# Prologue rebalanced: bias split and selector build on GpSimd, quantised-operand evacuation on VectorE, FFN steps moved ahead of the last input projection

A Trainium2 kernel in raw Bass, reviewed for correctness before it was run.

## The reference

~~~python
import numpy as np
import jax
import jax.numpy as jnp
def _softmax(x, axis=-1):
    return jax.nn.softmax(x, axis=axis)
def _gelu(x):
    return jax.nn.gelu(x, approximate=True)
def _silu(x):
    return jax.nn.silu(x)
def _sigmoid(x):
    return jax.nn.sigmoid(x)
def _layernorm(x, axis=-1, eps=1e-05):
    m = jnp.mean(x, axis=axis, keepdims=True)
    v = jnp.var(x, axis=axis, keepdims=True)
    return (x - m) / jnp.sqrt(v + eps)
def _scatter_add(tgt, idx, src, axis=0):
    return tgt.at[idx].add(src)
def _segment_sum(src, seg, n):
    return jax.ops.segment_sum(src, seg, n)
kernel_name = 'mk_recurrent_d1_jaxref_r8_dfaeb2'
def setup_inputs(seed: int=0):
    np.random.seed(seed)
    _w = jnp.asarray
    def _L0_attn_setup():
        import jax, jax.numpy as jnp
        import numpy as np
        from jax import lax
        D_MODEL, D_STATE, D_CONV, EXPAND = (128, 16, 4, 2)
        D_INNER = D_MODEL * EXPAND
        BATCH, SEQ = (4, 256)
        def _mamba_forward(x, W_in, conv_w, conv_b, W_x, W_dt, b_dt, A_log, D, W_out):
            batch, seq_len, _ = x.shape
            xz = x @ W_in
            x_in, z = jnp.split(xz, 2, axis=-1)
            x_c = lax.conv_general_dilated(x_in.transpose(0, 2, 1), conv_w, window_strides=(1,), padding=[(D_CONV - 1, 0)], feature_group_count=D_INNER, dimension_numbers=('NCH', 'OIH', 'NCH')) + conv_b[None, :, None]
            x_conv = jax.nn.silu(x_c.transpose(0, 2, 1))
            A = -jnp.exp(A_log)
            Bm, Cm = jnp.split(x_conv @ W_x, 2, axis=-1)
            dt = jax.nn.softplus(x_conv @ W_dt + b_dt)
            def step(h, ins):
                u_t, dt_t, B_t, C_t = ins
                dA = jnp.exp(dt_t[:, :, None] * A)
                h = dA * h + (dt_t * u_t)[:, :, None] * B_t[:, None, :]
                y_t = jnp.einsum('bdn,bn->bd', h, C_t)
                return (h, y_t)
            h0 = jnp.zeros((batch, D_INNER, D_STATE), dtype=x.dtype)
            xs = (x_conv.transpose(1, 0, 2), dt.transpose(1, 0, 2), Bm.transpose(1, 0, 2), Cm.transpose(1, 0, 2))
            _, ys = lax.scan(step, h0, xs)
            y = ys.transpose(1, 0, 2)
            y = y + x_conv * D
            y = y * jax.nn.silu(z)
            return y @ W_out
        key = jax.random.key(seed)
        ks = jax.random.split(key, 9)
        s = lambda fan_in: 1.0 / np.sqrt(fan_in)
        return {'x': jax.random.normal(ks[0], (BATCH, SEQ, D_MODEL), dtype=jnp.float32), 'W_in': jax.random.normal(ks[1], (D_MODEL, 2 * D_INNER), dtype=jnp.float32) * s(D_MODEL), 'conv_w': jax.random.normal(ks[2], (D_INNER, 1, D_CONV), dtype=jnp.float32) * s(D_CONV), 'conv_b': jax.random.normal(ks[3], (D_INNER,), dtype=jnp.float32) * 0.01, 'W_x': jax.random.normal(ks[4], (D_INNER, 2 * D_STATE), dtype=jnp.float32) * s(D_INNER), 'W_dt': jax.random.normal(ks[5], (D_INNER, D_INNER), dtype=jnp.float32) * s(D_INNER), 'b_dt': jax.random.normal(ks[6], (D_INNER,), dtype=jnp.float32) * 0.01, 'A_log': jnp.log(jnp.arange(1, D_STATE + 1, dtype=jnp.float32)), 'D': jnp.ones((D_INNER,), dtype=jnp.float32), 'W_out': jax.random.normal(ks[7], (D_INNER, D_MODEL), dtype=jnp.float32) * s(D_INNER)}
    _L0_attn_in = _L0_attn_setup()
    def _L0_ffn_setup():
        import jax, jax.numpy as jnp
        import numpy as np
        B, S, N_EMBD = (4, 512, 128)
        HIDDEN = 4 * N_EMBD
        M_BITS_FC = 3
        M_BITS_PROJ = 3
        BLOCK_K = 32
        def block_quant(v, m_bits, bk):
            *lead, K = v.shape
            vb = v.reshape(*lead, K // bk, bk)
            amax = jnp.max(jnp.abs(vb), axis=-1, keepdims=True)
            tiny = jnp.asarray(2.0 ** (-126), v.dtype)
            e = jnp.floor(jnp.log2(jnp.maximum(amax, tiny)))
            scale = jnp.exp2(e - m_bits)
            q = jnp.round(vb / scale) * scale
            q = vb + jax.lax.stop_gradient(q - vb)
            return q.reshape(v.shape)
        def lowprec_linear(x, w, b, m_bits, bk):
            xq = block_quant(x, m_bits, bk)
            wq = block_quant(w, m_bits, bk)
            return jnp.einsum('bsk,nk->bsn', xq, wq) + b
        key = jax.random.key(seed)
        k0, k1, k2 = jax.random.split(key, 3)
        x = jax.random.normal(k0, (B, S, N_EMBD), jnp.float32)
        w_fc = jax.random.normal(k1, (HIDDEN, N_EMBD), jnp.float32) * (1.0 / np.sqrt(N_EMBD))
        b_fc = jnp.zeros((HIDDEN,), jnp.float32)
        w_proj = jax.random.normal(k2, (N_EMBD, HIDDEN), jnp.float32) * (1.0 / np.sqrt(HIDDEN))
        b_proj = jnp.zeros((N_EMBD,), jnp.float32)
        return {'x': x, 'w_fc': w_fc, 'b_fc': b_fc, 'w_proj': w_proj, 'b_proj': b_proj}
    _L0_ffn_in = _L0_ffn_setup()
    _d = {'L0_attn_x': _L0_attn_in['x'], 'L0_attn_W_in': _L0_attn_in['W_in'], 'L0_attn_conv_w': _L0_attn_in['conv_w'], 'L0_attn_conv_b': _L0_attn_in['conv_b'], 'L0_attn_W_x': _L0_attn_in['W_x'], 'L0_attn_W_dt': _L0_attn_in['W_dt'], 'L0_attn_b_dt': _L0_attn_in['b_dt'], 'L0_attn_A_log': _L0_attn_in['A_log'], 'L0_attn_D': _L0_attn_in['D'], 'L0_attn_W_out': _L0_attn_in['W_out'], 'L0_ffn_w_fc': _L0_ffn_in['w_fc'], 'L0_ffn_b_fc': _L0_ffn_in['b_fc'], 'L0_ffn_w_proj': _L0_ffn_in['w_proj'], 'L0_ffn_b_proj': _L0_ffn_in['b_proj']}
    _x0 = _d['L0_attn_x']
    _d['L0_attn_x'] = jax.random.normal(jax.random.fold_in(jax.random.key(seed), 1), (4, 512, 128), dtype=_x0.dtype)
    del _x0
    return _d
def reference(L0_attn_x, L0_attn_W_in, L0_attn_conv_w, L0_attn_conv_b, L0_attn_W_x, L0_attn_W_dt, L0_attn_b_dt, L0_attn_A_log, L0_attn_D, L0_attn_W_out, L0_ffn_w_fc, L0_ffn_b_fc, L0_ffn_w_proj, L0_ffn_b_proj):
    def _L0_attn_ref(x, W_in, conv_w, conv_b, W_x, W_dt, b_dt, A_log, D, W_out):
        import jax, jax.numpy as jnp
        import numpy as np
        from jax import lax
        D_MODEL, D_STATE, D_CONV, EXPAND = (128, 16, 4, 2)
        D_INNER = D_MODEL * EXPAND
        BATCH, SEQ = (4, 256)
        def _mamba_forward(x, W_in, conv_w, conv_b, W_x, W_dt, b_dt, A_log, D, W_out):
            batch, seq_len, _ = x.shape
            xz = x @ W_in
            x_in, z = jnp.split(xz, 2, axis=-1)
            x_c = lax.conv_general_dilated(x_in.transpose(0, 2, 1), conv_w, window_strides=(1,), padding=[(D_CONV - 1, 0)], feature_group_count=D_INNER, dimension_numbers=('NCH', 'OIH', 'NCH')) + conv_b[None, :, None]
            x_conv = jax.nn.silu(x_c.transpose(0, 2, 1))
            A = -jnp.exp(A_log)
            Bm, Cm = jnp.split(x_conv @ W_x, 2, axis=-1)
            dt = jax.nn.softplus(x_conv @ W_dt + b_dt)
            def step(h, ins):
                u_t, dt_t, B_t, C_t = ins
                dA = jnp.exp(dt_t[:, :, None] * A)
                h = dA * h + (dt_t * u_t)[:, :, None] * B_t[:, None, :]
                y_t = jnp.einsum('bdn,bn->bd', h, C_t)
                return (h, y_t)
            h0 = jnp.zeros((batch, D_INNER, D_STATE), dtype=x.dtype)
            xs = (x_conv.transpose(1, 0, 2), dt.transpose(1, 0, 2), Bm.transpose(1, 0, 2), Cm.transpose(1, 0, 2))
            _, ys = lax.scan(step, h0, xs)
            y = ys.transpose(1, 0, 2)
            y = y + x_conv * D
            y = y * jax.nn.silu(z)
            return y @ W_out
        return _mamba_forward(x, W_in, conv_w, conv_b, W_x, W_dt, b_dt, A_log, D, W_out)
    def _L0_ffn_ref(x, w_fc, b_fc, w_proj, b_proj):
        import jax, jax.numpy as jnp
        import numpy as np
        B, S, N_EMBD = (4, 512, 128)
        HIDDEN = 4 * N_EMBD
        M_BITS_FC = 3
        M_BITS_PROJ = 3
        BLOCK_K = 32
        def block_quant(v, m_bits, bk):
            *lead, K = v.shape
            vb = v.reshape(*lead, K // bk, bk)
            amax = jnp.max(jnp.abs(vb), axis=-1, keepdims=True)
            tiny = jnp.asarray(2.0 ** (-126), v.dtype)
            e = jnp.floor(jnp.log2(jnp.maximum(amax, tiny)))
            scale = jnp.exp2(e - m_bits)
            q = jnp.round(vb / scale) * scale
            q = vb + jax.lax.stop_gradient(q - vb)
            return q.reshape(v.shape)
        def lowprec_linear(x, w, b, m_bits, bk):
            xq = block_quant(x, m_bits, bk)
            wq = block_quant(w, m_bits, bk)
            return jnp.einsum('bsk,nk->bsn', xq, wq) + b
        h = lowprec_linear(x, w_fc, b_fc, M_BITS_FC, BLOCK_K)
        h = jax.nn.gelu(h, approximate=False)
        return lowprec_linear(h, w_proj, b_proj, M_BITS_PROJ, BLOCK_K)
    x = L0_attn_x
    xn = _layernorm(x, axis=-1)
    s = _L0_attn_ref(xn, L0_attn_W_in, L0_attn_conv_w, L0_attn_conv_b, L0_attn_W_x, L0_attn_W_dt, L0_attn_b_dt, L0_attn_A_log, L0_attn_D, L0_attn_W_out)
    g = _silu(_L0_ffn_ref(xn, L0_ffn_w_fc, L0_ffn_b_fc, L0_ffn_w_proj, L0_ffn_b_proj))
    x = x + s * g
    return x
_drawn_inputs = setup_inputs
def setup_inputs(seed=0):
    import zlib
    import numpy as np
    out = dict(_drawn_inputs(seed))
    spreads = {'L0_attn_D': (1.0, 0.569), 'L0_ffn_b_fc': (0.0, 0.1), 'L0_ffn_b_proj': (0.0, 0.1)}
    factors = {'L0_attn_conv_b': 8.0, 'L0_attn_b_dt': 40.79}
    for name, (base, spread) in spreads.items():
        noise = np.random.default_rng([zlib.crc32(name.encode()), seed]).standard_normal(out[name].shape)
        drawn = base * np.exp(spread * noise) if base else spread * noise
        out[name] = jnp.asarray(drawn.astype(out[name].dtype))
    for name, factor in factors.items():
        out[name] = (out[name] * factor).astype(out[name].dtype)
    return out
~~~

## The kernel before

This version passed the check below.

Parts that the change does not touch are left out, as marked.

~~~python
import concourse.bass as bass
from concourse import mybir
from contextlib import ExitStack
def mamba_gated_ffn_kernel(
    nc: bass.Bass,
    x: bass.AP,
    W_in: bass.AP,
    conv_w: bass.AP,
    conv_b: bass.AP,
    W_x: bass.AP,
    W_dt: bass.AP,
    b_dt: bass.AP,
    A_log: bass.AP,
    D: bass.AP,
    W_out: bass.AP,
    w_fc: bass.AP,
    b_fc: bass.AP,
    w_proj: bass.AP,
    b_proj: bass.AP,
    out: bass.AP,
):
    f32 = mybir.dt.float32
    i32 = mybir.dt.int32
    bf16 = mybir.dt.bfloat16
    ALU = mybir.AluOpType
    ACT = mybir.ActivationFunctionType
    AXX = mybir.AxisListType.X
    P = 128
    B, S, DM = x.shape
    DI = W_dt.shape[0]
    NH = DI // P
    NS = A_log.shape[0]
    TAPS = conv_w.shape[2]
    PAD = TAPS - 1
    HID = w_fc.shape[0]
    KC = HID // P
    TB = S // P
    NB = B * TB
    QB = 32
    M_BITS = 3
    MAGIC = 1.5 * 2.0 ** (23 - M_BITS)
    EXP_MASK = 0x7F800000
    SIGN_OFF = 0x7FFFFFFF
    TINY = 2.0 ** -126
    EPS = 1e-5
    SPLIT = 3
    R = 2 * NS
# ... lines 48 to 50 left out
    with ctx:
        def sb(name, shape, dt=f32):
            return ctx.enter_context(nc.sbuf_tensor(name, shape, dt))
        def sem(name):
            return ctx.enter_context(nc.semaphore(name))
# ... lines 56 to 58 left out
        cb = sb("cb", [P, NH])
        wx3 = sb("wx3", [P, NH, SPLIT, R])
        wdt = sb("wdt", [P, NH, DI])
        bdt = sb("bdt", [P, NH])
# ... lines 63 to 65 left out
        dskip = sb("dskip", [P, NH])
        diagd = sb("diagd", [P, NH, P])
        wout = sb("wout", [P, NH, DM])
        wfc = sb("wfc", [P, KC, DM])
        wpj = sb("wpj", [P, HID])
        wam = sb("wam", [P, 2 * HID // QB])
        wmg = sb("wmg", [P, 2 * HID // QB])
        wq = sb("wq", [P, 2, HID], bf16)
        wqT = sb("wqT", [P, 2, HID], bf16)
        bias = sb("bias", [SPLIT, HID + DM])
        bhi = sb("bhi", [SPLIT, 2, HID + DM], bf16)
        bres = sb("bres", [SPLIT, 2, HID + DM])
        later = sb("later", [SPLIT, 2])
        bsp = sb("bsp", [SPLIT, HID + DM], bf16)
        ones3 = sb("ones3", [SPLIT, P], bf16)
        ident = sb("ident", [P, P])
        identb = sb("identb", [P, P], bf16)
        sel = sb("sel", [SPLIT * R, R, P], bf16)
        xt = sb("xt", [P, NB, DM])
        xn = sb("xn", [P, NB, DM])
        stat = sb("stat", [P, NB, 6])
        mv = sb("mv", [P, NB, 2])
        std = sb("std", [P, NB])
        rstd = sb("rstd", [P, NB])
        eps = sb("eps", [P, 2])
        xam = sb("xam", [P, NB * DM // QB])
        xmg = sb("xmg", [P, NB * DM // QB])
        turned = sb("turned", [P, B * (PAD + S) + NB * DM])
        xqs = turned[:, B * (PAD + S):].bitcast(bf16).rearrange("p (a k m) -> p a k m", a=2, k=NB)
        xq, xqT = xqs[:, 0, :, :], xqs[:, 1, :, :]
        xnTb = turned[:, 0:B * (PAD + S)].rearrange("p (b s) -> p b s", b=B)
        xc = sb("xc", [P, NH, B, S])
# ... lines 98 to 101 left out
        bct = sb("bct", [2 * R, S])
        parts = sb("parts", [SPLIT * R, B, S], bf16)
        hf = sb("hf", [P, 2, TB, HID])
        ham = sb("ham", [P, 2, TB * HID // QB])
        hmg = sb("hmg", [P, 2, TB * HID // QB])
        hq = sb("hq", [P, 2, TB, HID], bf16)
# ... lines 108 to 111 left out
        RB, RH, RC = 4, 4, 4
# ... lines 113 to 117 left out
            "p (b h s) -> p b h s", b=B - 1, h=NH)
        yg = sb("yg", [P, NH, S])
        ps = ctx.enter_context(nc.psum_tensor("ps", [P, 8, S], f32))
        ld_x = [sem(f"ld_x{b}") for b in range(B)]
        ld_in = sem("ld_in")
        ld_w = sem("ld_w")
        s_id = sem("s_id")
        s_ident = sem("s_ident")
        s_sel = sem("s_sel")
        s_wk = sem("s_wk")
        s_wm = sem("s_wm")
        s_hm = sem("s_hm")
        s_dtu = sem("s_dtu")
        s_dbu = sem("s_dbu")
        s_v = sem("s_v")
        s_var = sem("s_var")
        s_xn = sem("s_xn")
        s_xmg = sem("s_xmg")
        s_xq = sem("s_xq")
        s_wmg = sem("s_wmg")
        s_wq = sem("s_wq")
        s_bsp = sem("s_bsp")
        s_aneg = sem("s_aneg")
        s_diag = sem("s_diag")
        s_pad = sem("s_pad")
        s_conv = sem("s_conv")
        s_parts = sem("s_parts")
        s_abs = sem("s_abs")
        s_dt = sem("s_dt")
        s_hmg = sem("s_hmg")
        s_hq = sem("s_hq")
        s_scan = sem("s_scan")
        s_hc = sem("s_hc")
        s_yfree = sem("s_yfree")
# ... lines 152 to 156 left out
        s_std = sem("s_std")
        s_tev = sem("s_tev")
        s_u = sem("s_u")
        s_mev = sem("s_mev")
# ... lines 161 to 168 left out
        s_da = sem("s_da")
        s_tps = sem("s_tps")
        s_mps = sem("s_mps")
        s_vps = sem("s_vps")
# ... lines 173 to 179 left out
        T_BANK, M_BANK, BC_BANK, V_BANK, G_BANK = (0, 1), (2, 3, 4), (5, 1, 5, 4), (6, 7), 0
        DA_BANK, BB_BANK, CB_BANK, Y_BANK, O_BANK = 0, 3, (4, 5), 6, 2
        LAST_BANK = (O_BANK, CB_BANK[0])
        CREDIT_SCAN, CREDIT_B, CREDIT_SUM = NH * RB, RB, NH * RC
        CREDIT_DA = CREDIT_SCAN - NH + 1
        LEAD, LEAD_COPY = 5, 2
        GATE_AT, PROJ_AT, FINAL_AT, ADD_AT = 1, 3, 9, 13
        SKIP_AT = 9
        SILU_AT, STEPS_AT = 15, 13
        BACK_AT = 0
        BACK_LAG = 5
        T_W, T_XQ = B, B + 2
        M_STEPS = ["in0", "in1", "in2", "in3", "fc0", "fc1", "fc2", "fc3"]
        V_STEPS = ["dt0", "dt1", "dt2", "hq0", "dt3", "hq1", "hq2", "hq3"]
        BACK = 2
        BACK_STEPS = [(b, j) for b in range(BACK, B) for j in range(NH + 1)]
        M_SLOTS, V_SLOTS = 2 * NH, NH
        assert M_SLOTS == TB and V_SLOTS == TB * KC // 8
        def in_part(b, i):
            return (i + NH) % M_SLOTS if b == 0 else i
        def m_slot(step, j):
            return M_SLOTS * M_STEPS.index(step) + j
        def v_slot(step, j):
            return V_SLOTS * V_STEPS.index(step) + j
        def conv_done(b, k, j):
            return ((b - 1) * TAPS + k) * NH + j + 1
        def back_step(n):
            k, off = divmod(n - BACK_AT, 2)
            return BACK_STEPS[k] if off == 0 and 0 <= k < len(BACK_STEPS) else None
        def tbank(i):
            return ps[:, T_BANK[i % 2], :]
        def mbank(i):
# ... lines 212 to 221 left out
        IN_LOADS = [
# ... lines 223 to 227 left out
        W_LOADS = [
# ... lines 229 to 238 left out
        IN_LOADED, LOADED = 16 * len(IN_LOADS), 16 * len(W_LOADS)
        @block.sync
        def _(sp):
            with nc.allow_non_contiguous_dma(reason="per-channel vectors, one element per partition"):
                sp.dma_start(xt[:, 0:TB, :], x_v[0]).then_inc(ld_x[0], 16)
                for dst, src in IN_LOADS:
                    sp.dma_start(dst, src).then_inc(ld_in, 16)
                for b in range(1, B):
                    sp.dma_start(xt[:, b * TB:(b + 1) * TB, :], x_v[b]).then_inc(ld_x[b], 16)
                for dst, src in W_LOADS:
                    sp.dma_start(dst, src).then_inc(ld_w, 16)
            for b in range(B - 1):
                sp.wait_ge(s_res, b + 1)
# ... lines 252 to 259 left out
        def _(pool):
            pool.memset(ident[:, :], 0.0).then_inc(s_id, 1)
            pool.memset(ones3[:, :], 1.0).then_inc(s_id, 1)
            pool.wait_ge(s_id, 1)
            pool.affine_select(out=ident[:, :], in_=ident[:, :], compare_op=ALU.not_equal, fill=1.0, base=0,
                               pattern=[[-1, P]], channel_multiplier=1).then_inc(s_ident, 1)
            pool.wait_ge(s_ident, 1)
            pool.tensor_copy(identb[:, :], ident[:, :]).then_inc(s_ident, 1)
            pool.wait_ge(ld_in, IN_LOADED)
            pool.tensor_tensor(wk[:, :, :], win[:, 0:DI].unsqueeze(1).broadcast_to([P, TAPS, DI]),
                               cw.rearrange("p (d k) -> p k d", k=TAPS), ALU.mult).then_inc(s_wk, 1)
            pool.wait_ge(s_wmg, 1)
            pool.tensor_tensor(blocks(wtmp[:, 0:HID]), blocks(flat(wfc[:, :, :])), spread(wmg[:, 0:HID // QB]),
                               ALU.add).then_inc(s_wm, 1)
            pool.tensor_tensor(blocks(wtmp[:, HID:2 * HID]), blocks(wpj[:, :]), spread(wmg[:, HID // QB:]),
                               ALU.add).then_inc(s_wm, 1)
            pool.memset(sel[:, :, :], 0.0).then_inc(s_id, 1)
            pool.wait_ge(s_id, 3)
            for k in range(SPLIT):
                pool.affine_select(out=sel[:, :, :], in_=sel[:, :, :], compare_op=ALU.not_equal, fill=1.0,
                                   base=-R * k, pattern=[[-1, R], [0, P]], channel_multiplier=1).then_inc(s_sel, 1)
                pool.wait_ge(s_sel, k + 1)
            for b in range(B):
                pool.wait_ge(s_hmg, b + 1)
                pool.tensor_tensor(blocks(flat(hf[:, b % 2, :, :])), blocks(flat(hf[:, b % 2, :, :])), spread(hmg[:, b % 2, :]),
                                   ALU.add).then_inc(s_hm, 1)
                if b == 0:
                    pool.wait_ge(s_wk, 1)
                if b >= 2:
                    pool.wait_ge(s_vps, v_slot(f"hq{b - 2}", V_SLOTS - 1) + 1)
                pool.wait_ge(s_hm, b + 1)
                pool.tensor_tensor(blocks(flat(hq[:, b % 2, :, :])), blocks(flat(hf[:, b % 2, :, :])),
                                   spread(hmg[:, b % 2, :]), ALU.subtract).then_inc(s_hq, 1)
            def dbu_unit(b, n, unit, ready):
                pool.wait_ge(s_dtu, ready)
                pool.wait_ge(s_bsb, unit)
                pool.tensor_tensor(dbu[:, n % RB, :].rearrange("p (h s) -> p h s", h=NH), dtu[:, :, b, :],
                                   bsb[:, n % RB, :].unsqueeze(1).broadcast_to([P, NH, S]),
                                   ALU.mult).then_inc(s_dbu, 1)
            for n in range(NS):
                dbu_unit(0, n, n + 1, 1)
            with pool.Fori(1, B) as b:
                for n in range(NS):
                    dbu_unit(b, n, pool.snap(pool.to_reg(b * NS + (n + 1))), B)
                    if n == ADD_AT:
                        last_og = pool.snap(pool.to_reg(b))
                        rows = bass.ds((b - 1) * TB, TB)
                        pool.wait_ge(s_sel, SPLIT)
                        pool.wait_ge(s_og, last_og)
                        pool.tensor_tensor(xt[:, rows, :], xt[:, rows, :], g[:, rows, :], ALU.add).then_inc(s_res, 1)
        @block.scalar
        def _(act):
            act.wait_ge(s_pad, 2)
            act.activation(eps[:, 1:2], eps[:, 0:1], ACT.Sqrt).then_inc(s_std, 1)
            def deviation(b):
                act.wait_ge(s_var, b + 1)
                act.activation(std[:, b * TB:(b + 1) * TB], mv[:, b * TB:(b + 1) * TB, 1], ACT.Sqrt,
                               bias=eps[:, 0:1]).then_inc(s_std, 1)
            def t_out(i, dst, src):
                act.wait_ge(s_tps, i + 1)
                act.activation(dst, src, ACT.Copy).then_inc(s_tev, 1)
            def x_out(b):
                t_out(b, xnTb[:, b, PAD:PAD + S], tbank(b))
            def silus(b):
                for at in range(2 * NH):
                    i, j = m_slot(f"in{b}", at), in_part(b, at)
# ... lines 326 to 328 left out
                    elif j < NH:
                        act.activation(xc[:, j, b, :], mbank(i), ACT.Silu, bias=cb[:, j:j + 1]).then_inc(s_mev, 1)
                    else:
                        act.activation(sz[:, j - NH, b, :], mbank(i), ACT.Silu).then_inc(s_mev, 1)
            def conv_silu(b):
                for j in range(NH):
                    act.wait_ge(s_conv, conv_done(b, TAPS - 1, j))
                    act.activation(xc[:, j, b, :], xc[:, j, b, :], ACT.Silu, bias=cb[:, j:j + 1]).then_inc(s_u, 1)
            def gelus(b):
                if b >= 2:
# ... lines 339 to 350 left out
            def g_out(b):
                act.wait_ge(s_gps, b + 1)
                act.activation(g[:, b * TB:(b + 1) * TB, :],
                               ps[:, G_BANK if b < BACK else O_BANK, :].rearrange("p (a c) -> p a c", c=DM),
                               ACT.Copy).then_inc(s_gev, 1)
            def bc_out(b):
                act.wait_ge(s_bcps, b + 1)
                act.activation(parts[:, b, :], ps[0:SPLIT * R, BC_BANK[b], :], ACT.Copy).then_inc(s_hi, 1)
            def dt_out(b):
                for j in range(NH):
                    i = v_slot(f"dt{b}", j)
                    act.wait_ge(s_vps, i + 1)
                    act.activation(spv[:, j, b, :], vbank(i), ACT.Identity, bias=bdt[:, j:j + 1]).then_inc(s_vev, 1)
            def sp_exp(b):
                act.wait_ge(s_abs, b + 1)
                act.activation(dts[:, :, b, :], dts[:, :, b, :], ACT.Exp, scale=-1.0).then_inc(s_spe, 1)
            def sp_ln(b):
                act.wait_ge(s_spe, b + 1)
                act.activation(dts[:, :, b, :], dts[:, :, b, :], ACT.Ln, bias=1.0).then_inc(s_ln, 1)
            def silu_ffn():
                act.wait_ge(s_gev, B)
# ... lines 372 to 375 left out
            deviation(0)
            x_out(0)
            deviation(1)
            x_out(1)
            deviation(2)
            deviation(3)
            act.wait_ge(ld_in, IN_LOADED)
            silus(0)
            x_out(2)
            silus(1)
            x_out(3)
            silus(2)
            silus(3)
            for k in range(2):
                t_out(T_W + k, wqT[:, k, :], tbank(T_W + k).bitcast(bf16)[:, 0:HID])
            for b in range(B):
                t_out(T_XQ + b, xqT[:, b * TB:(b + 1) * TB, :],
                      tbank(T_XQ + b).bitcast(bf16)[:, 0:S].rearrange("p (a c) -> p a c", c=P))
            conv_silu(1)
            gelus(0)
            gelus(1)
            act.wait_ge(ld_w, LOADED)
            dt_out(0)
            bc_out(0)
            conv_silu(2)
            conv_silu(3)
            dt_out(1)
            gelus(2)
            dt_out(2)
            gelus(3)
            for j in range(V_SLOTS):
                hq_out(0, j)
            bc_out(1)
            dt_out(3)
            act.activation(aexp[:, :], alog[:, :], ACT.Exp).then_inc(s_aexp, 1)
            sp_exp(0)
            g_out(0)
            sp_exp(1)
            sp_exp(2)
            for j in range(V_SLOTS):
                hq_out(1, j)
            sp_exp(3)
            sp_ln(0)
            bc_out(2)
            g_out(1)
            sp_ln(1)
            b_copy(0, 0)
            sp_ln(2)
            bc_out(3)
            b_copy(1, 1)
            sp_ln(3)
# ... lines 427 to 452 left out
            batch(B - 1, True, False)
        @block.vector
        def _(v):
            chain = [0]
            def link(ins):
                chain[0] += 1
                ins.then_inc(s_v, 1)
            def linked():
                v.wait_ge(s_v, chain[0])
            v.memset(xnTb[:, :, 0:PAD], 0.0).then_inc(s_pad, 1)
            v.memset(xin[:, :, :, 0:PAD], 0.0)
            v.memset(eps[:, 0:1], EPS).then_inc(s_pad, 1)
            def stats(b):
                v.wait_ge(ld_x[b], 16)
                for k in range(b * TB, (b + 1) * TB):
                    link(v.bn_stats(stat[:, k, :], xt[:, k, :]))
                linked()
                for k in range(b * TB, (b + 1) * TB):
                    last = v.bn_aggr(mv[:, k, :], stat[:, k, :])
                last.then_inc(s_var, 1)
            def normalise(b):
                v.wait_ge(s_std, b + 2)
                link(v.reciprocal(rstd[:, b * TB:(b + 1) * TB], std[:, b * TB:(b + 1) * TB]))
                v.wait_ge(s_var, b + 1)
                linked()
                for k in range(b * TB, (b + 1) * TB):
                    v.tensor_scalar(xn[:, k, :], xt[:, k, :], mv[:, k, 0:1], rstd[:, k:k + 1],
                                    ALU.subtract, ALU.mult).then_inc(s_xn, 1)
            for b in range(B):
                stats(b)
                normalise(b)
            def exponent(am, mg, done):
                link(v.tensor_scalar(am.bitcast(i32), am.bitcast(i32), EXP_MASK, None, ALU.bitwise_and))
                linked()
                v.tensor_scalar(mg, am, TINY, MAGIC, ALU.max, ALU.mult).then_inc(done, 1)
            v.wait_ge(ld_w, LOADED)
            link(v.tensor_reduce(wam[:, 0:HID // QB], blocks(flat(wfc[:, :, :])), AXX, ALU.max,
                                 apply_absolute_value=True))
            link(v.tensor_reduce(wam[:, HID // QB:], blocks(wpj[:, :]), AXX, ALU.max, apply_absolute_value=True))
            linked()
            exponent(wam[:, :], wmg[:, :], s_wmg)
            v.wait_ge(s_xn, NB)
            link(v.tensor_reduce(xam[:, :], blocks(flat(xn[:, :, :])), AXX, ALU.max, apply_absolute_value=True))
            linked()
            exponent(xam[:, :], xmg[:, :], s_xmg)
            v.wait_ge(s_xmg, 1)
            link(v.tensor_tensor(blocks(flat(hf[:, 0, :, :])), blocks(flat(xn[:, :, :])), spread(xmg[:, :]), ALU.add))
            linked()
            v.tensor_tensor(blocks(flat(xq)), blocks(flat(hf[:, 0, :, :])), spread(xmg[:, :]), ALU.subtract).then_inc(s_xq, 1)
            v.wait_ge(s_wm, 2)
            v.wait_ge(s_wmg, 1)
            for k in range(2):
                v.tensor_tensor(blocks(wq[:, k, :]), blocks(wtmp[:, k * HID:(k + 1) * HID]),
                                spread(wmg[:, k * (HID // QB):(k + 1) * (HID // QB)]),
                                ALU.subtract).then_inc(s_wq, 1)
            v.wait_ge(s_ident, 1)
            link(v.tensor_scalar(later[:, 0:1], ident[0:SPLIT, 0:1], 1.0, None, ALU.subtract))
            link(v.tensor_scalar(later[:, 1:2], ident[0:SPLIT, 2:3], -1.0, None, ALU.mult))
            res = bias
            for k in range(SPLIT - 1):
                link(v.tensor_copy(bhi[:, k, :], res[:, :] if k == 0 else res))
                linked()
                link(v.scalar_tensor_tensor(bres[:, k, :], bhi[:, k, :], later[:, k:k + 1],
                                            res[:, :] if k == 0 else res, ALU.mult, ALU.add))
                linked()
                res = bres[:, k, :]
            v.tensor_copy(bsp[:, :], res).then_inc(s_bsp, 1)
            def conv(b):
                for k in range(TAPS):
                    for j in range(NH):
                        src = xin[:, b - 1, j, k:k + S]
                        if k == 0:
                            v.wait_ge(s_mev, m_slot(f"in{b}", j) + 1)
                            ins = v.tensor_scalar(xc[:, j, b, :], src, taps[:, j, 0:1], None, ALU.mult)
                        else:
                            v.wait_ge(s_conv, conv_done(b, k - 1, j))
                            ins = v.scalar_tensor_tensor(xc[:, j, b, :], src, taps[:, j, k:k + 1], xc[:, j, b, :],
                                                         ALU.mult, ALU.add)
                        ins.then_inc(s_conv, 1)
            for k in range(NH):
                diag = v.tensor_scalar(diagd[:, k, :], ident[:, :], dskip[:, k:k + 1], None, ALU.mult)
            diag.then_inc(s_diag, 1)
            def hidden_exponents(b):
                v.wait_ge(s_mev, m_slot(f"fc{b}", TB - 1) + 1)
                link(v.tensor_reduce(ham[:, b % 2, :], blocks(flat(hf[:, b % 2, :, :])), AXX, ALU.max,
                                     apply_absolute_value=True))
                if b >= 2:
# ... lines 540 to 542 left out
            def split(b):
                v.wait_ge(s_hi, b + 1)
                link(v.tensor_tensor(bct[:, :], ps[0:2 * R, BC_BANK[b], :], parts[0:2 * R, b, :], ALU.subtract))
                linked()
                link(v.tensor_copy(parts[0:2 * R, b, :], bct[:, :]))
                linked()
                link(v.tensor_tensor(bct[0:R, :], bct[0:R, :], parts[0:R, b, :], ALU.subtract))
                linked()
                v.tensor_copy(parts[0:R, b, :], bct[0:R, :]).then_inc(s_parts, 1)
            def magnitude(b):
                v.wait_ge(s_vev, v_slot(f"dt{b}", NH - 1) + 1)
                v.tensor_scalar(dts[:, :, b, :].bitcast(i32), spv[:, :, b, :].bitcast(i32), SIGN_OFF, None,
                                ALU.bitwise_and).then_inc(s_abs, 1)
            def time_steps(b):
                v.wait_ge(s_ln, b + 1)
                v.scalar_tensor_tensor(dts[:, :, b, :], spv[:, :, b, :], 0.0, dts[:, :, b, :],
                                       ALU.max, ALU.add).then_inc(s_dt, 1)
                v.wait_ge(s_dt, b + 1)
                v.tensor_tensor(dtu[:, :, b, :], dts[:, :, b, :], xc[:, :, b, :], ALU.mult).then_inc(s_dtu, 1)
            conv(1)
            conv(2)
            hidden_exponents(0)
            conv(3)
            hidden_exponents(1)
            magnitude(0)
            split(0)
            magnitude(1)
            hidden_exponents(2)
            magnitude(2)
            hidden_exponents(3)
            v.wait_ge(s_parts, 1)
            split(1)
            magnitude(3)
            v.wait_ge(s_aexp, 1)
            v.tensor_scalar(aneg[:, :], aexp[:, :], -1.0, None, ALU.mult).then_inc(s_aneg, 1)
            time_steps(0)
            v.wait_ge(s_parts, 2)
# ... lines 580 to 587 left out
            split(B - 1)
            v.wait_ge(s_mev, M_SLOTS * len(M_STEPS))
            def scan_counts(b, n):
                counts = [b * NS + (n - RH + 1), b * NS + (n + 1 + CREDIT_B)] + [
                    b * (NH * NS) + (NH * n + j + 1) for j in range(NH)]
                return counts if isinstance(b, int) else [v.snap(v.to_reg(c)) for c in counts]
            def scans(n, counts, slot_used):
# ... lines 595 to 597 left out
                for j in range(NH):
                    v.wait_ge(s_da, counts[2 + j])
                    v.tensor_tensor_scan(hb[:, n % RH, j * S:(j + 1) * S], ps[:, DA_BANK + j, :],
                                         dbu[:, n % RB, j * S:(j + 1) * S],
                                         0.0, ALU.mult, ALU.add).then_inc(s_scan, 1)
            def product(b, n):
                v.wait_ge(s_cps, b * NS + n + 1)
                v.wait_ge(s_scan, b * (NH * NS) + NH * (n + 1) + CREDIT_SCAN)
                v.wait_ge(s_sum, b * (NH * NS) + NH * (n + 1))
                v.tensor_tensor(hc[:, n % RC, :].rearrange("p (h s) -> p h s", h=NH),
                                hb[:, n % RH, :].rearrange("p (h s) -> p h s", h=NH),
                                ps[:, CB_BANK[n % 2], :].unsqueeze(1).broadcast_to([P, NH, S]),
                                ALU.mult).then_inc(s_hc, 1)
            def gate(b):
                v.wait_ge(s_sum, (b + 1) * (NH * NS) + CREDIT_SUM)
                for j in range(NH):
                    v.tensor_tensor(yg[:, j, :], sz[:, j, b, :], ps[:, Y_BANK + j, :], ALU.mult).then_inc(s_yfree, 1)
            def final(b):
                v.wait_ge(s_g, 1)
                v.wait_ge(s_ops, b * TB + TB)
                gb = g[:, bass.ds(b * TB, TB), :]
                v.tensor_tensor(gb, gb, ps[:, O_BANK, :].rearrange("p (a c) -> p a c", c=DM),
                                ALU.mult).then_inc(s_og, 1)
            def finish():
                n, b = NS - 1, B - 1
# ... lines 623 to 625 left out
                for j in range(NH):
                    v.tensor_tensor(hc[:, n % RC, j * S:(j + 1) * S], hb[:, n % RH, j * S:(j + 1) * S],
                                    ps[:, CB_BANK[n % 2], :], ALU.mult).then_inc(s_last, 1)
                for j in range(NH):
                    v.wait_ge(s_sum, B * NH * NS + CREDIT_SUM - (NH - 1 - j))
                    v.tensor_tensor(yg[:, j, :], sz[:, j, b, :], ps[:, Y_BANK + j, :], ALU.mult).then_inc(s_yfree, 1)
                rows = [slice(b * TB + part * (TB // 2), b * TB + (part + 1) * (TB // 2)) for part in range(2)]
                for part in range(2):
                    v.wait_ge(s_ops, b * TB + (part + 1) * (TB // 2))
                    v.tensor_tensor(g[:, rows[part], :], g[:, rows[part], :],
                                    ps[:, LAST_BANK[part], 0:S // 2].rearrange("p (a c) -> p a c", c=DM),
                                    ALU.mult).then_inc(s_ogl, 1)
                for part in range(2):
                    v.wait_ge(s_ogl, part + 1)
                    v.tensor_tensor(xt[:, rows[part], :], xt[:, rows[part], :], g[:, rows[part], :],
                                    ALU.add).then_inc(s_rest, 1)
            def batch(b, first):
                counts = scan_counts(b, 0)
# ... lines 644 to 664 left out
        def _(pe):
            def x_turn(b):
                pe.wait_ge(s_xn, TB * (b + 1))
                if b >= 2:
                    pe.wait_ge(s_tev, b - 1)
                for k in range(TB):
                    mm = pe.transpose(tbank(b)[:, k * P:(k + 1) * P], xn[:, b * TB + k, :], ident[:, :])
                mm.then_inc(s_tps, 1)
            def m_free(i):
                if i >= len(M_BANK):
                    pe.wait_ge(s_mev, i - len(M_BANK) + 1)
            def v_free(i):
                if i >= len(V_BANK):
                    pe.wait_ge(s_vev, i - len(V_BANK) + 1)
            def in_proj(b):
                pe.wait_ge(s_tev, b + 1)
                for at in range(2 * NH):
                    i, j = m_slot(f"in{b}", at), in_part(b, at)
                    m_free(i)
                    if j < NH and b == 0:
                        if j == 0:
                            pe.wait_ge(s_wk, 1)
                        for k in range(TAPS):
                            mm = pe.matmul(mbank(i), wk[:, k, j * P:(j + 1) * P], xnTb[:, b, k:k + S],
                                           start=(k == 0), stop=(k == TAPS - 1))
                    else:
                        mm = pe.matmul(mbank(i), win[:, j * P:(j + 1) * P], xnTb[:, b, PAD:PAD + S],
                                       start=True, stop=True)
                    mm.then_inc(s_mps, 1)
            def turn(i, srcs):
                pe.wait_ge(s_tev, i - 1)
                dst = tbank(i).bitcast(bf16)
                for k, src in enumerate(srcs):
                    mm = pe.transpose(dst[:, k * P:(k + 1) * P], src, identb[:, :])
                mm.then_inc(s_tps, 1)
            def fc(b):
                pe.wait_ge(s_tev, T_XQ + b + 1)
                for j in range(TB):
                    i = m_slot(f"fc{b}", j)
                    m_free(i)
                    pe.matmul(mbank(i), ones3[:, :], bsp[:, 0:HID], start=True, stop=False)
                    pe.matmul(mbank(i), xqT[:, b * TB + j, :], wqT[:, 0, :], start=False,
                              stop=True).then_inc(s_mps, 1)
            def hq_turn(b, j):
                pe.wait_ge(s_hq, b + 1)
                i = v_slot(f"hq{b}", j)
                if b < BACK:
                    v_free(i)
                    dst = vbank(i).bitcast(bf16)
                else:
                    pe.wait_ge(s_vev, i)
                    pe.wait_ge(s_gev, b)
                    dst = ps[:, O_BANK, :].bitcast(bf16)
                for a in range(2):
                    for c in range(KC):
                        o = (a * KC + c) * P
                        mm = pe.transpose(dst[:, o:o + P], hq[:, b % 2, 2 * j + a, c * P:(c + 1) * P], identb[:, :])
                mm.then_inc(s_vps, 1)
            def proj(b):
                pe.wait_ge(s_vev, v_slot(f"hq{b}", V_SLOTS - 1) + 1)
                if b >= 1:
                    pe.wait_ge(s_gev, b)
                else:
                    pe.wait_ge(s_tev, T_XQ + B)
                for t in range(TB):
                    dst = ps[:, G_BANK if b < BACK else O_BANK, t * DM:(t + 1) * DM]
                    pe.matmul(dst, ones3[:, :], bsp[:, HID:HID + DM], start=True, stop=False)
                    for c in range(KC):
                        mm = pe.matmul(dst, hqT[:, t, c, :], wqT[:, 1, c * P:(c + 1) * P],
                                       start=False, stop=(c == KC - 1))
                mm.then_inc(s_gps, 1)
            def u_ready(b):
                if b >= 1:
                    pe.wait_ge(s_u, NH * b)
                else:
                    pe.wait_ge(s_mev, m_slot(f"in{b}", 2 * NH - 1) + 1)
            def bc(b):
                u_ready(b)
                if b >= 2:
                    pe.wait_ge(s_parts, b - 1)
                for k in range(NH):
                    mm = pe.matmul(ps[0:SPLIT * R, BC_BANK[b], :], wx3[:, k, :, :].rearrange("p a r -> p (a r)"),
                                   xc[:, k, b, :], start=(k == 0), stop=(k == NH - 1))
                mm.then_inc(s_bcps, 1)
            def dt(b):
                u_ready(b)
                for j in range(NH):
                    i = v_slot(f"dt{b}", j)
                    v_free(i)
                    for k in range(NH):
                        mm = pe.matmul(vbank(i), wdt[:, k, j * P:(j + 1) * P], xc[:, k, b, :],
                                       start=(k == 0), stop=(k == NH - 1))
                    mm.then_inc(s_vps, 1)
            def spread_b(b, n):
                pe.matmul(ps[:, BB_BANK, :], sel[:, n, :], parts[:, b, :], start=True, stop=True).then_inc(s_bps, 1)
            pe.wait_ge(s_ident, 2)
            x_turn(0)
            x_turn(1)
            pe.wait_ge(ld_in, IN_LOADED)
            in_proj(0)
            x_turn(2)
            in_proj(1)
            x_turn(3)
            in_proj(2)
            in_proj(3)
            for k in range(2):
                pe.wait_ge(s_wq, k + 1)
                turn(T_W + k, [wq[:, k, c * P:(c + 1) * P] for c in range(KC)])
            pe.wait_ge(s_xq, 1)
            for b in range(B):
                turn(T_XQ + b, [xq[:, b * TB + k, :] for k in range(TB)])
            pe.wait_ge(s_bsp, 1)
            pe.wait_ge(s_id, 2)
            fc(0)
            fc(1)
            dt(0)
            bc(0)
            dt(1)
            fc(2)
            dt(2)
            fc(3)
            for j in range(V_SLOTS):
                hq_turn(0, j)
            bc(1)
            dt(3)
            proj(0)
            for j in range(V_SLOTS):
                hq_turn(1, j)
            bc(2)
            proj(1)
            pe.wait_ge(s_mev, M_SLOTS * len(M_STEPS))
            pe.wait_ge(s_parts, 1)
            pe.wait_ge(s_sel, SPLIT)
            spread_b(0, 0)
            bc(3)
            pe.wait_ge(s_bsb, 1)
            spread_b(0, 1)
            def spread_c(b, n):
                pe.matmul(ps[:, CB_BANK[n % 2], :], sel[:, NS + n, :], parts[:, b, :],
                          start=True, stop=True).then_inc(s_cps, 1)
            def skip(b, j, part):
                t = slice(part * (S // 2), (part + 1) * (S // 2))
                pe.matmul(ps[:, Y_BANK + j, t], diagd[:, j, :], xc[:, j, b, t], start=False, stop=False,
                          skip_group_check=True)
            def add_up(n, j):
                pe.matmul(ps[:, Y_BANK + j, :], ident[:, :], hc[:, n % RC, j * S:(j + 1) * S],
                          start=(n == 0), stop=(n == NS - 1), skip_group_check=True).then_inc(s_sum, 1)
            def out_proj(b, t):
                pe.wait_ge(s_yfree, (b + 2) * NH)
                for k in range(NH):
                    mm = pe.matmul(ps[:, O_BANK, t * DM:(t + 1) * DM], yg[:, k, t * P:(t + 1) * P],
                                   wout[:, k, :], start=(k == 0), stop=(k == NH - 1))
                mm.then_inc(s_ops, 1)
# ... lines 818 to 864 left out
_INS = ['L0_attn_x', 'L0_attn_W_in', 'L0_attn_conv_w', 'L0_attn_conv_b', 'L0_attn_W_x', 'L0_attn_W_dt',
        'L0_attn_b_dt', 'L0_attn_A_log', 'L0_attn_D', 'L0_attn_W_out', 'L0_ffn_w_fc', 'L0_ffn_b_fc',
        'L0_ffn_w_proj', 'L0_ffn_b_proj']
_OUTS = [((4, 512, 128), 'float32')]
def kernel(**inputs):
# ... lines 870 to 875 left out
    for name in _INS:
        a = _np.ascontiguousarray(inputs[name])
        arrays[f"in_{name}_dram"] = a
        args.append(nc.dram_tensor(f"in_{name}_dram", a.shape, _mybir.dt.from_np(a.dtype), kind="ExternalInput").ap())
    for i, (shape, dtype) in enumerate(_OUTS):
        dt = _mybir.dt.from_np(_np.dtype(dtype))
        args.append(nc.dram_tensor(f"out_{i}_dram", shape, dt, kind="ExternalOutput").ap())
# ... lines 883 to 887 left out
~~~

## The change

The change shortens the prologue before the scan. The three-way bf16 bias split moves from VectorE to GpSimd, and the selector is built as a small mask and widened by one broadcast copy instead of three full-size selects. VectorE takes over copying the transposed quantised weights and activations out of PSUM, counted by a new `s_qev`. `fc0` and `fc1` run before `in3`, and the orders of the PE, ScalarE and VectorE streams are rearranged to match.

~~~diff
--- before.py
+++ after.py
@@ -74,13 +74,15 @@
         wqT = sb("wqT", [P, 2, HID], bf16)
         bias = sb("bias", [SPLIT, HID + DM])
         bhi = sb("bhi", [SPLIT, 2, HID + DM], bf16)
         bres = sb("bres", [SPLIT, 2, HID + DM])
+        btake = sb("btake", [SPLIT, HID + DM])
         later = sb("later", [SPLIT, 2])
         bsp = sb("bsp", [SPLIT, HID + DM], bf16)
         ones3 = sb("ones3", [SPLIT, P], bf16)
         ident = sb("ident", [P, P])
         identb = sb("identb", [P, P], bf16)
+        selm = sb("selm", [SPLIT * R, R])
         sel = sb("sel", [SPLIT * R, R, P], bf16)
         xt = sb("xt", [P, NB, DM])
         xn = sb("xn", [P, NB, DM])
         stat = sb("stat", [P, NB, 6])
@@ -126,8 +128,10 @@
         s_sel = sem("s_sel")
         s_wk = sem("s_wk")
         s_wm = sem("s_wm")
         s_hm = sem("s_hm")
+        s_split = sem("s_split")
+        s_bsp = sem("s_bsp")
         s_dtu = sem("s_dtu")
         s_dbu = sem("s_dbu")
         s_v = sem("s_v")
         s_var = sem("s_var")
@@ -135,9 +139,10 @@
         s_xmg = sem("s_xmg")
         s_xq = sem("s_xq")
         s_wmg = sem("s_wmg")
         s_wq = sem("s_wq")
-        s_bsp = sem("s_bsp")
+        s_later = sem("s_later")
+        s_qev = sem("s_qev")
         s_aneg = sem("s_aneg")
         s_diag = sem("s_diag")
         s_pad = sem("s_pad")
         s_conv = sem("s_conv")
@@ -188,9 +193,9 @@
         SILU_AT, STEPS_AT = 15, 13
         BACK_AT = 0
         BACK_LAG = 5
         T_W, T_XQ = B, B + 2
-        M_STEPS = ["in0", "in1", "in2", "in3", "fc0", "fc1", "fc2", "fc3"]
+        M_STEPS = ["in0", "in1", "in2", "fc0", "fc1", "in3", "fc2", "fc3"]
         V_STEPS = ["dt0", "dt1", "dt2", "hq0", "dt3", "hq1", "hq2", "hq3"]
         BACK = 2
         BACK_STEPS = [(b, j) for b in range(BACK, B) for j in range(NH + 1)]
         M_SLOTS, V_SLOTS = 2 * NH, NH
@@ -272,14 +277,28 @@
             pool.tensor_tensor(blocks(wtmp[:, 0:HID]), blocks(flat(wfc[:, :, :])), spread(wmg[:, 0:HID // QB]),
                                ALU.add).then_inc(s_wm, 1)
             pool.tensor_tensor(blocks(wtmp[:, HID:2 * HID]), blocks(wpj[:, :]), spread(wmg[:, HID // QB:]),
                                ALU.add).then_inc(s_wm, 1)
-            pool.memset(sel[:, :, :], 0.0).then_inc(s_id, 1)
+            pool.wait_ge(ld_w, LOADED)
+            pool.wait_ge(s_later, 2)
+            res = bias[:, :]
+            for k in range(SPLIT - 1):
+                pool.tensor_copy(bhi[:, k, :], res).then_inc(s_split, 1)
+                pool.wait_ge(s_split, 3 * k + 1)
+                pool.tensor_tensor(btake[:, :], bhi[:, k, :], later[:, k:k + 1].broadcast_to([SPLIT, HID + DM]),
+                                   ALU.mult).then_inc(s_split, 1)
+                pool.wait_ge(s_split, 3 * k + 2)
+                pool.tensor_tensor(bres[:, k, :], res, btake[:, :], ALU.add).then_inc(s_split, 1)
+                pool.wait_ge(s_split, 3 * k + 3)
+                res = bres[:, k, :]
+            pool.tensor_copy(bsp[:, :], res).then_inc(s_bsp, 1)
+            pool.memset(selm[:, :], 0.0).then_inc(s_id, 1)
             pool.wait_ge(s_id, 3)
             for k in range(SPLIT):
-                pool.affine_select(out=sel[:, :, :], in_=sel[:, :, :], compare_op=ALU.not_equal, fill=1.0,
-                                   base=-R * k, pattern=[[-1, R], [0, P]], channel_multiplier=1).then_inc(s_sel, 1)
+                pool.affine_select(out=selm[:, :], in_=selm[:, :], compare_op=ALU.not_equal, fill=1.0,
+                                   base=-R * k, pattern=[[-1, R]], channel_multiplier=1).then_inc(s_sel, 1)
                 pool.wait_ge(s_sel, k + 1)
+            pool.tensor_copy(sel[:, :, :], selm[:, :].unsqueeze(2).broadcast_to([SPLIT * R, R, P])).then_inc(s_sel, 1)
             for b in range(B):
                 pool.wait_ge(s_hmg, b + 1)
                 pool.tensor_tensor(blocks(flat(hf[:, b % 2, :, :])), blocks(flat(hf[:, b % 2, :, :])), spread(hmg[:, b % 2, :]),
                                    ALU.add).then_inc(s_hm, 1)
@@ -303,9 +322,9 @@
                     dbu_unit(b, n, pool.snap(pool.to_reg(b * NS + (n + 1))), B)
                     if n == ADD_AT:
                         last_og = pool.snap(pool.to_reg(b))
                         rows = bass.ds((b - 1) * TB, TB)
-                        pool.wait_ge(s_sel, SPLIT)
+                        pool.wait_ge(s_sel, SPLIT + 1)
                         pool.wait_ge(s_og, last_og)
                         pool.tensor_tensor(xt[:, rows, :], xt[:, rows, :], g[:, rows, :], ALU.add).then_inc(s_res, 1)
         @block.scalar
         def _(act):
@@ -384,29 +403,24 @@
             x_out(2)
             silus(1)
             x_out(3)
             silus(2)
-            silus(3)
-            for k in range(2):
-                t_out(T_W + k, wqT[:, k, :], tbank(T_W + k).bitcast(bf16)[:, 0:HID])
-            for b in range(B):
-                t_out(T_XQ + b, xqT[:, b * TB:(b + 1) * TB, :],
-                      tbank(T_XQ + b).bitcast(bf16)[:, 0:S].rearrange("p (a c) -> p a c", c=P))
-            conv_silu(1)
             gelus(0)
             gelus(1)
             act.wait_ge(ld_w, LOADED)
+            silus(3)
+            conv_silu(1)
             dt_out(0)
+            conv_silu(2)
             bc_out(0)
-            conv_silu(2)
+            dt_out(1)
+            dt_out(2)
             conv_silu(3)
-            dt_out(1)
+            bc_out(1)
             gelus(2)
-            dt_out(2)
             gelus(3)
             for j in range(V_SLOTS):
                 hq_out(0, j)
-            bc_out(1)
             dt_out(3)
             act.activation(aexp[:, :], alog[:, :], ACT.Exp).then_inc(s_aexp, 1)
             sp_exp(0)
             g_out(0)
@@ -461,8 +475,11 @@
                 v.wait_ge(s_v, chain[0])
             v.memset(xnTb[:, :, 0:PAD], 0.0).then_inc(s_pad, 1)
             v.memset(xin[:, :, :, 0:PAD], 0.0)
             v.memset(eps[:, 0:1], EPS).then_inc(s_pad, 1)
+            v.wait_ge(s_ident, 1)
+            v.tensor_scalar(later[:, 0:1], ident[0:SPLIT, 0:1], 1.0, None, ALU.subtract).then_inc(s_later, 1)
+            v.tensor_scalar(later[:, 1:2], ident[0:SPLIT, 2:3], -1.0, None, ALU.mult).then_inc(s_later, 1)
             def stats(b):
                 v.wait_ge(ld_x[b], 16)
                 for k in range(b * TB, (b + 1) * TB):
                     link(v.bn_stats(stat[:, k, :], xt[:, k, :]))
@@ -504,20 +521,16 @@
             for k in range(2):
                 v.tensor_tensor(blocks(wq[:, k, :]), blocks(wtmp[:, k * HID:(k + 1) * HID]),
                                 spread(wmg[:, k * (HID // QB):(k + 1) * (HID // QB)]),
                                 ALU.subtract).then_inc(s_wq, 1)
-            v.wait_ge(s_ident, 1)
-            link(v.tensor_scalar(later[:, 0:1], ident[0:SPLIT, 0:1], 1.0, None, ALU.subtract))
-            link(v.tensor_scalar(later[:, 1:2], ident[0:SPLIT, 2:3], -1.0, None, ALU.mult))
-            res = bias
-            for k in range(SPLIT - 1):
-                link(v.tensor_copy(bhi[:, k, :], res[:, :] if k == 0 else res))
-                linked()
-                link(v.scalar_tensor_tensor(bres[:, k, :], bhi[:, k, :], later[:, k:k + 1],
-                                            res[:, :] if k == 0 else res, ALU.mult, ALU.add))
-                linked()
-                res = bres[:, k, :]
-            v.tensor_copy(bsp[:, :], res).then_inc(s_bsp, 1)
+            def q_out(i, dst, src):
+                v.wait_ge(s_tps, i + 1)
+                v.tensor_copy(dst, src).then_inc(s_qev, 1)
+            for k in range(2):
+                q_out(T_W + k, wqT[:, k, :], tbank(T_W + k).bitcast(bf16)[:, 0:HID])
+            for b in range(B):
+                q_out(T_XQ + b, xqT[:, b * TB:(b + 1) * TB, :],
+                      tbank(T_XQ + b).bitcast(bf16)[:, 0:S].rearrange("p (a c) -> p a c", c=P))
             def conv(b):
                 for k in range(TAPS):
                     for j in range(NH):
                         src = xin[:, b - 1, j, k:k + S]
@@ -559,12 +572,12 @@
                                        ALU.max, ALU.add).then_inc(s_dt, 1)
                 v.wait_ge(s_dt, b + 1)
                 v.tensor_tensor(dtu[:, :, b, :], dts[:, :, b, :], xc[:, :, b, :], ALU.mult).then_inc(s_dtu, 1)
             conv(1)
+            hidden_exponents(0)
             conv(2)
-            hidden_exponents(0)
+            hidden_exponents(1)
             conv(3)
-            hidden_exponents(1)
             magnitude(0)
             split(0)
             magnitude(1)
             hidden_exponents(2)
@@ -691,15 +704,18 @@
                         mm = pe.matmul(mbank(i), win[:, j * P:(j + 1) * P], xnTb[:, b, PAD:PAD + S],
                                        start=True, stop=True)
                     mm.then_inc(s_mps, 1)
             def turn(i, srcs):
-                pe.wait_ge(s_tev, i - 1)
+                if i - 2 < B:
+                    pe.wait_ge(s_tev, i - 1)
+                else:
+                    pe.wait_ge(s_qev, i - 1 - B)
                 dst = tbank(i).bitcast(bf16)
                 for k, src in enumerate(srcs):
                     mm = pe.transpose(dst[:, k * P:(k + 1) * P], src, identb[:, :])
                 mm.then_inc(s_tps, 1)
             def fc(b):
-                pe.wait_ge(s_tev, T_XQ + b + 1)
+                pe.wait_ge(s_qev, T_XQ + b + 1 - B)
                 for j in range(TB):
                     i = m_slot(f"fc{b}", j)
                     m_free(i)
                     pe.matmul(mbank(i), ones3[:, :], bsp[:, 0:HID], start=True, stop=False)
@@ -724,9 +740,9 @@
                 pe.wait_ge(s_vev, v_slot(f"hq{b}", V_SLOTS - 1) + 1)
                 if b >= 1:
                     pe.wait_ge(s_gev, b)
                 else:
-                    pe.wait_ge(s_tev, T_XQ + B)
+                    pe.wait_ge(s_qev, T_XQ)
                 for t in range(TB):
                     dst = ps[:, G_BANK if b < BACK else O_BANK, t * DM:(t + 1) * DM]
                     pe.matmul(dst, ones3[:, :], bsp[:, HID:HID + DM], start=True, stop=False)
                     for c in range(KC):
@@ -765,9 +781,8 @@
             x_turn(2)
             in_proj(1)
             x_turn(3)
             in_proj(2)
-            in_proj(3)
             for k in range(2):
                 pe.wait_ge(s_wq, k + 1)
                 turn(T_W + k, [wq[:, k, c * P:(c + 1) * P] for c in range(KC)])
             pe.wait_ge(s_xq, 1)
@@ -776,26 +791,27 @@
             pe.wait_ge(s_bsp, 1)
             pe.wait_ge(s_id, 2)
             fc(0)
             fc(1)
+            in_proj(3)
             dt(0)
             bc(0)
             dt(1)
+            dt(2)
+            bc(1)
             fc(2)
-            dt(2)
             fc(3)
             for j in range(V_SLOTS):
                 hq_turn(0, j)
-            bc(1)
             dt(3)
             proj(0)
             for j in range(V_SLOTS):
                 hq_turn(1, j)
             bc(2)
             proj(1)
             pe.wait_ge(s_mev, M_SLOTS * len(M_STEPS))
             pe.wait_ge(s_parts, 1)
-            pe.wait_ge(s_sel, SPLIT)
+            pe.wait_ge(s_sel, SPLIT + 1)
             spread_b(0, 0)
             bc(3)
             pe.wait_ge(s_bsb, 1)
             spread_b(0, 1)
~~~

## The check

The check is the build for the chip, then a run in the instruction-level simulator with its race detector on. The run must end, and the outputs must be finite and agree with the reference within bounds. The ways it can end:

A. it passes
B. a data race: two accesses to the same memory (SBUF, PSUM or DRAM) that nothing orders, a PSUM bank conflict among them
C. a semaphore race: a wait that different increments can meet, or an increment or clear that is not ordered with a wait and can change what the wait sees
D. deadlock or hang: instructions wait on each other for ever, whether the build finds the cycle, the simulator stops, or the run times out
E. NaN or inf turns up in an output or on the way
F. wrong values: finite, but they differ from the reference by more than the check allows
G. a read of memory that was never written or still holds another tile's data, or an access out of bounds
H. the build refuses the kernel: no space, an operand or instruction that the hardware rules do not allow, or a check of the builder such as low-precision accumulation
I. the chip stops the program with an error

## The review, before the run

Constants: B=4, TB=4, NH=2, T_W=4, T_XQ=6, SPLIT=3, R=32.

**Banks 0 and 1, the least trusted place.** The transposes use `tbank(i)` for i=0..9.
- `turn(4)` and `turn(5)` wait for `s_tev` 3 and 4, which are `x_out(2)` and `x_out(3)`. `turn(6..9)` wait for `s_qev` 1..4, each being the copy that last read that bank.
- `s_tev` now ends at 4, and the largest visible wait on it is 4. `s_qev` ends at 6: `fc(b)` waits for 3+b, and `proj(0)` waits for `T_XQ`=6 before using bank 0.
- `bc(1)` writes bank 1 (`BC_BANK[1]`) and now precedes `fc(2)` and `fc(3)`. PE has then waited only for `s_qev` 4, while `q_out(9)` reads bank 1 as the sixth copy.
- `u_ready(1)` still closes this gap. It needs `s_u` ≥ 2 from `conv_silu(1)`, which needs `s_conv` 7 and 8 from `conv(1)`, and VectorE issues `conv(1)` after every `q_out`. The passing version already uses a later instruction's increment to cover earlier ones on the same engine (`last.then_inc(s_var, 1)`).

**M slots.** PE issues in0, in1, in2, fc0, fc1, in3, fc2, fc3. ScalarE drains silus 0–2, gelus 0–1, silus 3, gelus 2–3. Both match `M_STEPS`, so `m_free` and `s_mev` keep their meaning, and the total stays 32.

**V slots.** PE and ScalarE both follow dt0, dt1, dt2, hq0, dt3, hq1. `V_STEPS` is unchanged.

**Deadlock.**
- VectorE stops in `q_out(4)` until PE passes `in_proj(2)`, which needs ScalarE's `x_out(2)` and silus 0–2.
- PE then waits for `s_bsp`. GpSimd reaches it after `s_wmg`, `ld_w` and `s_later`, all raised by earlier VectorE or DMA work.
- `conv_silu(2)` needs `conv(2)`, behind `hidden_exponents(0)`, which needs `s_mev` 16; `gelus(0)` is already done. `conv(3)` follows `hidden_exponents(1)` (`s_mev` 20) and waits for in3 slots, which `silus(3)` fills before `conv_silu(3)`.
- `dt(2)` needs `s_u` 4 and `s_vev` 3 and 4, and ScalarE runs `conv_silu(2)` and `dt_out(1)` before `dt_out(2)`. No cycle found.

**Bias split.** `s_split` rises 1..6 and the waits are 3k+1, 3k+2, 3k+3. `btake` is rewritten only after the previous add is known to be complete. `later` is ordered by `s_later` ≥ 2. Multiplying by 0 or -1 is exact, so `res + btake` equals the old fused operation. Broadcast operands were already used on GpSimd.

**Selector.** `selm` is cleared (`s_id` 3), selected three times with a wait after each, and copied after `s_sel` ≥ 3. Readers wait for `SPLIT + 1`. 0 and 1 are exact in bf16.

**Reuse of SBUF.**
- `turned` holds `xnTb` and the quantised x, and its size suggests that a later 4096-word tensor may share it. `in_proj(3)` still precedes `dt(0)`.
- If `spv` lies there contiguously, in either (h b s) or (b h s) order, batches 0–2 stop before the `xqT` blocks of batches 2 and 3. Only `dt_out(3)` reaches those, and it follows `gelus(3)`.
- The scratch use of `hf[:, 0]` is ordered by `s_xq`, the PE transposes and fc0 before `gelus(0)` writes it.

**Operand rules.** VectorE reads bf16 from PSUM and writes bf16 SBUF. The PSUM skill page allows such reads, and the shapes [128,512] and [128,4,128] agree. GpSimd touches only SBUF.

**Space.** `btake` adds 2560 bytes per partition and `selm` adds 128. Several declarations are hidden, so the total cannot be proved. This is the main residual risk of a refused build.

**Semaphores.** `s_qev`, `s_later`, `s_split` and `s_bsp` each have a single producing engine.

Chances: A 83%, B 6%, C 1%, D 3%, E 0.5%, F 1.5%, G 1%, H 3.5%, I 0.5%.

Forecast: A

## The result

The version passed the check.

## Which parts matter

Each of these was run through the same check:

- the change without its part at lines 465 to 695 (from `def stats(b):`) of the kernel before: deadlocked ("DeadlockException: Deadlock detected! / simulate(): machine quiescent with 65 timeline(s) still parked — deadlock: /   core 0 I-100: parked on SemWait { wait: SyncWait { sync_type: semaphore, id: 123, ant_name: Some("s_later"), wait_mode: sem_ge_imm, wait_value: Some(2), wait_reg: None }, receive_overhead_ns: 35 }")
- the change without its part at lines 701 to 769 (from `pe.wait_ge(s_tev, T_XQ + b + 1)`) of the kernel before: deadlocked ("DeadlockException: Deadlock detected! / simulate(): machine quiescent with 42 timeline(s) still parked — deadlock: /   core 0 I-1179: parked on SemWait { wait: SyncWait { sync_type: semaphore, id: 155, ant_name: Some("s_tps"), wait_mode: sem_ge_imm, wait_value: Some(5), wait_reg: None }, receive_overhead_ns: 7 }")

## Why

The change moves six bank copies to another engine, moves one step in a shared bank rotation, and moves the bias split to GpSimd. The full version ran to the end with the race detector on. The two partial runs show how tightly these parts depend on one another.

**Producer of `later`.** GpSimd issues `pool.wait_ge(s_later, 2)` before its split. The only increments are VectorE's two `tensor_scalar` instructions, now placed before `def stats(b):`. The first partial run restores lines 465 to 695, so nothing raises `s_later` (the restored code writes `later` under `s_v`) while the GpSimd wait stays. It deadlocked with a timeline parked on `s_later`, `wait_value: Some(2)`. In the full version VectorE needs only `s_ident` 1 there, which GpSimd raises earlier in its own stream, so no cycle forms.

**Bank rotation M.** `m_free(i)` counts on PE and ScalarE visiting slots in `M_STEPS` order. With the new list, in0–in2 take slots 0–11, fc0 and fc1 take 12–19, and in3 takes 20–23.

The second partial run restores lines 701 to 769, which puts `in_proj(3)` back ahead of the `turn` calls while `M_STEPS` keeps the new order (the added call after `fc(1)` lies outside these lines and stays too).
- In PE code order this step comes before `turn(4)`. Its first `m_free(20)` asks for `s_mev` ≥ 18.
- ScalarE can have raised only 12 by then, because the next work after `silus(2)` is `gelus(0)`, whose matmuls PE issues later.
- `x_turn(3)` has already raised `s_tps` to 4. VectorE's `q_out(4)` waits for 5, which only `turn(4)` can give, and PE never gets there.

The printed line is that VectorE wait, `s_tps` with `wait_value: Some(5)`. PE's own wait is worked out from the code. The same part also restores `fc`'s `s_tev` waits, starting at 7, where the printed ScalarE stream raises only 4. That would stop the run later (not run alone).

**Banks 0 and 1.** `turn(4)` and `turn(5)` wait for `s_tev` 3 and 4, the last `x_out` copies. `turn(6)` to `turn(9)` wait for `s_qev` 1 to 4, each the copy that last read the bank. Had `turn(6)` kept `pe.wait_ge(s_tev, i - 1)`, it would ask for 5 and never go (not run alone).

`bc(1)` now comes before `fc(2)` and `fc(3)`, so it writes bank 1 without a prior PE wait for `s_qev` 6. The order is indirect. `q_out(9)` precedes `conv(1)` on VectorE, `conv(1)` raises `s_conv` 7 and 8, `conv_silu(1)` raises `s_u` 2, and `bc(1)` needs that. As in the version before, it also follows `dt(2)`, which needs `s_u` 4 and so `conv(2)`, also behind the `q_out` calls. Issuing `conv(1)` before the `q_out` calls would remove the first cover and leave the one through `dt(2)` (not run).

**Bias split and selector.** `s_split` rises 1 to 6, and a wait stands between each step and the next. `later` holds only 0 and -1, so the product is exact and the add matches the old fused operation. `selm` is copied after `s_sel` 3, and readers wait for `SPLIT + 1`, which only that copy can complete.

**Not settled.** Each partial run reverts several places at once and prints one parked timeline out of 65 or 42. None isolates the earlier `bc(1)`, the GpSimd split, the selector copy or the new conv order. Those rest on the full pass and on reading the code. SBUF space and the lines left out rest on the pass alone.

## On a chip

The race detector accepted `bc(1)` writing bank 1 after `q_out(9)`, but no wait before it names that copy; by the code, the order goes through later VectorE work. The Trainium skill's PSUM page says the VectorE queue is strict FIFO and that a PE write meeting a VectorE read in one bank and quadrant raises a collision error, so this handover is worth a run on the chip. No chip run is shown.

## The review in hindsight

The forecast was right. Two steps decided it. The M-slot check compared the new PE and ScalarE orders with the new `M_STEPS`; the second partial run shows what follows when PE's order departs from that list. The deadlock check traced `s_bsp` back through `s_later` to earlier VectorE work; the first partial run shows that this producer is indispensable.

The review also found a handover with only indirect cover, `bc(1)` on bank 1, and closed it through `u_ready(1)`, `conv_silu(1)` and `conv(1)` with the correct counts 7 and 8. It did not mention that `bc(1)` also stands behind `dt(2)`, as it did before the change, which strengthens the argument.

The paragraph on `spv` and `turned` is conditional on lines left out, and no run isolates it. The space risk was rightly left open and is answered only by the pass.

## What to carry to other kernels

When a step moves within a rotation of banks, check that the slot list, the producing engine's order and the draining engine's order all moved together: the second partial run restored PE's early `in_proj(3)` beside the new list and hung. When copies move to another engine with a new semaphore, find every wait on the old one and recompute its reachable total. When an operation moves engines, find the instruction that raises each semaphore it now waits for; without the `s_later` producer, the first partial run hung. The parked wait a tool prints may be only a downstream victim, so walk back through the stalled engine's code order.
